# A change to a kernel

A Trainium2 kernel in Tile. Each change is traced through the code before it is run; then its result is given, and at the end why.

## The kernel

This version passes the check below.

~~~python
import math
from contextlib import ExitStack
import concourse.bass as bass
import concourse.tile as tile
from concourse import mybir
from concourse.bass import ds, ts
from concourse.masks import make_identity
from concourse._compat import with_exitstack
FP = mybir.dt.float32
I32 = mybir.dt.int32
AF = mybir.ActivationFunctionType
ALU = mybir.AluOpType
AX = mybir.AxisListType
PSUM = bass.MemoryType.PSUM
P = 128
BLK = 16
EPS = 1e-5
STEPS = 2.0**22
LEAST = 2.0**22 + 2.0
BELOW = 1.0 - 2.0**-22
@with_exitstack
def kernel_body(ctx: ExitStack, tc: tile.TileContext, x, wqT, bq, wkT, bk, wvT, bv, woT, bo,
                        w_gate, w_up, w_down, out):
    nc = tc.nc
    NB, S, D = x.shape
    DE = wqT.shape[1]
    FF = w_gate.shape[0]
    NT = NB * S // P
    GT = 8
    NG = NT // GT
    KD = D // P
    KE = DE // P
    NR = -(-FF // P)
    LAST = FF - (NR - 1) * P
    HALF = FF // 2
    SCALE = 1.0 / math.sqrt(D)
    const = ctx.enter_context(tc.tile_pool(name="const", bufs=1))
    x_g = x.rearrange("b s d -> (b s) d").rearrange("(g p j) d -> g p j d", p=P, j=GT)
    out_g = out.rearrange("b s d -> (b s) d").rearrange("(g p j) d -> g p j d", p=P, j=GT)
    def ffn_pools(phase, stack, side):
        xp = stack.enter_context(tc.tile_pool(name=f"f{phase}_x", bufs=1, side=side))
        return xp, stack.enter_context(tc.tile_pool(name=f"f{phase}_h", bufs=1, side=side))
    p_big = ctx.enter_context(tc.tile_pool(name="p_big", bufs=2, space=PSUM))
    p_t = ctx.enter_context(tc.tile_pool(name="p_t", bufs=2, space=PSUM))
    p_acc = ctx.enter_context(tc.tile_pool(name="p_acc", bufs=2, space=PSUM))
    small = ctx.enter_context(tc.tile_pool(name="small", bufs=2))
    ffn0 = ctx.enter_context(ExitStack())
    ffn0_pools = ffn_pools(0, ffn0, "right")
    prep = ctx.enter_context(ExitStack())
    wpool = prep.enter_context(tc.tile_pool(name="wprep", bufs=1, side="right"))
    xs = [const.tile([P, GT, D], FP, tag=f"x{g}", name=f"x{g}") for g in range(NG)]
    nc.scalar.dma_start(out=xs[0][:, 0:4, :], in_=x_g[0][:, 0:4, :])
    w_nat = []
    for name, w in (("gate", w_gate), ("up", w_up)):
        t = wpool.tile([P, NR, D], FP, tag=f"n_{name}", name=f"n_{name}")
        nc.gpsimd.memset(t[LAST:P, NR - 1, :], 0.0)
        nc.sync.dma_start(
            out=t[:, 0:NR - 1, :], in_=w[0:(NR - 1) * P, :].rearrange("(r p) k -> p r k", p=P)
        )
        nc.sync.dma_start(out=t[0:LAST, NR - 1, :], in_=w[(NR - 1) * P:FF, :])
        w_nat.append(t)
    wq_sb = wpool.tile([P, KD, DE], FP, tag="wq", name="wq_sb")
    wk_sb = wpool.tile([P, KD, DE], FP, tag="wk", name="wk_sb")
    wv_sb = wpool.tile([P, KD, DE], FP, tag="wv", name="wv_sb")
    wo_sb = wpool.tile([P, KE, D], FP, tag="wo", name="wo_sb")
    for t, w in ((wq_sb, wqT), (wk_sb, wkT), (wv_sb, wvT), (wo_sb, woT)):
        nc.sync.dma_start(out=t, in_=w.rearrange("(k p) e -> p k e", p=P))
    wd_nat = wpool.tile([P, KD, FF], FP, tag="n_down", name="n_down")
    nc.sync.dma_start(out=wd_nat, in_=w_down.rearrange("(r p) k -> p r k", p=P))
    nc.sync.dma_start(out=xs[0][:, 4:GT, :], in_=x_g[0][:, 4:GT, :])
    bq_sb = const.tile([P, KE], FP, tag="bq", name="bq_sb")
    bk_sb = const.tile([P, KE], FP, tag="bk", name="bk_sb")
    bv_sb = const.tile([P, KE], FP, tag="bv", name="bv_sb")
    bo_sb = wpool.tile([P, D], FP, tag="bo", name="bo_sb")
    nc.scalar.dma_start(out=bq_sb, in_=bq)
    nc.scalar.dma_start(out=bk_sb, in_=bk)
    nc.scalar.dma_start(out=bv_sb, in_=bv.rearrange("(c p) -> p c", p=P))
    nc.scalar.dma_start(out=bo_sb, in_=bo.partition_broadcast(P))
    for g in range(1, NG):
        nc.sync.dma_start(out=xs[g], in_=x_g[g])
    ident = const.tile([P, P], FP, tag="ident", name="ident")
    make_identity(nc, ident)
    ones = const.tile([P, P], FP, tag="ones", name="ones")
    nc.gpsimd.memset(ones, 1.0)
    tiny = const.tile([P, 1], FP, tag="tiny", name="tiny")
    nc.gpsimd.memset(tiny, 1e-12)
    wgu = const.tile([P, KD, 2 * FF], FP, tag="wgu", name="wgu")
    wd = const.tile([P, NR, D], FP, tag="wd", name="wd")
    wa = const.tile([P, KD, D], FP, tag="wa", name="wa")
    wvo = const.tile([P, KD, D], FP, tag="wvo", name="wvo")
    wkbq = const.tile([P, KD], FP, tag="wkbq", name="wkbq")
    wqbk = const.tile([P, D], FP, tag="wqbk", name="wqbk")
    bout = const.tile([P, D], FP, tag="bout", name="bout")
    bqbk = const.tile([P, 1], FP, tag="bqbk", name="bqbk")
    def quant(pool, y, n, tag, last, first=None):
        nb = n // BLK
        yb = y.rearrange("p (b k) -> p b k", k=BLK)
        scale = pool.tile([P, nb], FP, tag=f"{tag}_s", name=f"{tag}_s", bufs=2)
        nc.vector.tensor_reduce(scale, yb, AX.X, ALU.max, apply_absolute_value=True)
        nc.vector.scalar_tensor_tensor(scale, scale, 1.0 / 6.0, tiny.to_broadcast([P, nb]), ALU.mult, ALU.max)
        rec = pool.tile([P, nb], FP, tag=f"{tag}_r", name=f"{tag}_r", bufs=2)
        nc.vector.reciprocal(rec, scale)
        if first is None:
            nc.vector.scalar_tensor_tensor(
                yb, yb, BELOW, rec.unsqueeze(2).to_broadcast([P, nb, BLK]), ALU.mult, ALU.mult
            )
        else:
            nc.vector.scalar_tensor_tensor(rec, rec, BELOW, ones[:, 0:nb], ALU.mult, ALU.mult)
            first.tensor_tensor(yb, yb, rec.unsqueeze(2).to_broadcast([P, nb, BLK]), ALU.mult)
        m = pool.tile([P, n], FP, tag=f"{tag}_m", name=f"{tag}_m", bufs=2 if pool is wpool else 1)
        nc.scalar.activation(m, y, AF.Abs, scale=STEPS)
        nc.vector.scalar_tensor_tensor(y, m, LEAST, y, ALU.max, ALU.add)
        nc.vector.scalar_tensor_tensor(y, m, LEAST, y, ALU.max, ALU.subtract, reverse1=True)
        last.tensor_tensor(yb, yb, scale.unsqueeze(2).to_broadcast([P, nb, BLK]), ALU.mult)
    def normalise(pool, g, j0, n):
        mv = pool.tile([P, n, 2], FP, tag="mv", name=f"mv{g}_{j0}")
        for j in range(n):
            st = pool.tile([P, 6], FP, tag="bn", name=f"bn{g}_{j0 + j}")
            nc.vector.bn_stats(st, xs[g][:, j0 + j, :])
            nc.vector.bn_aggr(mv[:, j, :], st)
        var = pool.tile([P, n], FP, tag="var", name=f"var{g}_{j0}")
        nc.vector.tensor_scalar(var, mv[:, :, 1], EPS, None, ALU.add)
        sd = pool.tile([P, n], FP, tag="sd", name=f"sd{g}_{j0}")
        nc.scalar.activation(sd, var, AF.Sqrt)
        rstd = pool.tile([P, n], FP, tag="rstd", name=f"rstd{g}_{j0}")
        nc.vector.reciprocal(rstd, sd)
        nc.vector.tensor_tensor(sd, rstd, rstd, ALU.mult)
        nc.vector.tensor_tensor(sd, sd, var, ALU.mult)
        nc.vector.tensor_scalar(sd, sd, -0.5, 1.5, ALU.mult, ALU.add)
        nc.vector.tensor_tensor(rstd, rstd, sd, ALU.mult)
        shift = pool.tile([P, n], FP, tag="shift", name=f"shift{g}_{j0}")
        nc.vector.scalar_tensor_tensor(shift, mv[:, :, 0], -1.0, rstd, ALU.mult, ALU.mult)
        return j0, rstd, shift
    def normed(dst, g, j, stats):
        j0, rstd, shift = stats
        k = slice(j - j0, j - j0 + 1)
        nc.scalar.activation(dst, xs[g][:, j, :], AF.Identity, bias=shift[:, k], scale=rstd[:, k])
    n_bank = 0
    def bank(shape, name):
        nonlocal n_bank
        n_bank += 1
        pool, tag = ((p_t, "t"), (p_acc, "acc"))[n_bank % 2]
        return pool.tile(shape, FP, tag=tag, name=name)
    def chunk(r):
        return ds(min(r * P, FF - P), P)
    def gate_or_up(which):
        t = w_nat[which]
        quant(wpool, t.rearrange("p r k -> p (r k)"), NR * D, "qw", nc.gpsimd, nc.gpsimd)
        for kc in range(KD):
            for r0 in range(0, NR, 4):
                rs = range(r0, min(r0 + 4, NR))
                ps = bank([P, 4, P], f"wt{which}_{kc}_{r0}")
                for r in rs:
                    nc.tensor.transpose(ps[:, r - r0, :], t[:, r, ts(kc, P)], ident)
                n = min(FF - r0 * P, 4 * P)
                nc.scalar.copy(
                    wgu[:, kc, ds(which * FF + r0 * P, n)], ps.rearrange("p r k -> p (r k)")[:, 0:n]
                )
    def down():
        quant(wpool, wd_nat.rearrange("p r k -> p (r k)"), KD * FF, "qw", nc.gpsimd, nc.gpsimd)
        nc.gpsimd.memset(wd[0:P - LAST, NR - 1, :], 0.0)
        for ic in range(NR):
            ps = bank([P, KD, P], f"wtd{ic}")
            for r in range(KD):
                nc.tensor.transpose(ps[:, r, :], wd_nat[:, r, chunk(ic)], ident)
            p0 = 0 if ic < NR - 1 else P - LAST
            nc.scalar.copy(wd[p0:P, ic, :], ps.rearrange("p r k -> p (r k)")[p0:P, :])
    def fold():
        nat = {}
        for name, t in (("q", wq_sb), ("k", wk_sb), ("v", wv_sb)):
            e_sb = wpool.tile([P, KE, D], FP, tag=f"e_{name}", name=f"e_{name}")
            for c0 in range(0, KE, 2):
                ps = bank([P, 4, P], f"we_{name}{c0}")
                for c in range(2):
                    for kc in range(KD):
                        nc.tensor.transpose(ps[:, c * KD + kc, :], t[:, kc, ts(c0 + c, P)], ident)
                nc.scalar.copy(
                    e_sb[:, c0:c0 + 2, :].rearrange("p c d -> p (c d)"), ps.rearrange("p r k -> p (r k)")
                )
            nat[name] = e_sb
        for dst, left, right in ((wa, nat["q"], nat["k"]), (wvo, nat["v"], wo_sb)):
            for kc in range(KD):
                ps = bank([P, D], f"wm{kc}")
                for c in range(KE):
                    nc.tensor.matmul(
                        out=ps, lhsT=left[:, c, ts(kc, P)], rhs=right[:, c, :], start=(c == 0), stop=(c == KE - 1)
                    )
                nc.scalar.copy(dst[:, kc, :], ps)
        for kc in range(KD):
            ps = bank([P, 1], f"wb{kc}")
            for c in range(KE):
                nc.tensor.matmul(
                    out=ps, lhsT=nat["k"][:, c, ts(kc, P)], rhs=bq_sb[:, c:c + 1], start=(c == 0), stop=(c == KE - 1)
                )
            nc.scalar.copy(wkbq[:, kc:kc + 1], ps)
        for dst, row, right in ((wqbk, bk_sb, nat["q"]), (bout, bv_sb, wo_sb)):
            ps = bank([P, D], "wr")
            for c in range(KE):
                nc.tensor.matmul(
                    out=ps,
                    lhsT=row[:, c:c + 1].to_broadcast([P, P]),
                    rhs=right[:, c, :],
                    start=(c == 0),
                    stop=(c == KE - 1),
                )
            nc.scalar.copy(dst, ps)
        nc.gpsimd.tensor_tensor(bout, bout, bo_sb, ALU.add)
        bb = wpool.tile([P, KE], FP, tag="bb", name="bb")
        nc.gpsimd.tensor_tensor(bb, bq_sb, bk_sb, ALU.mult)
        ps = bank([P, KE], "wbb")
        nc.tensor.matmul(out=ps, lhsT=ones, rhs=bb, start=True, stop=True)
        nc.vector.tensor_reduce(bqbk, ps, AX.X, ALU.add)
    def ffn(phase, store, pools):
        XT = 4
        HT = 2
        xp, hp = pools
        stats = {}
        def inputs(i0):
            g, j0 = divmod(i0, GT)
            if i0 < GT:
                stats[g] = normalise(small, g, j0, XT)
            elif j0 == 0:
                stats[g] = normalise(small, g, 0, GT)
            xl = xp.tile([P, XT, D], FP, tag="xl", name=f"xl{phase}_{i0}")
            for u in range(XT):
                normed(xl[:, u, :], g, j0 + u, stats[g])
            quant(xp, xl.rearrange("p u d -> p (u d)"), XT * D, "qx", nc.gpsimd if i0 else nc.vector)
            xqT = xp.tile([P, XT, KD, P], FP, tag="xqT", name=f"xqT{phase}_{i0}", bufs=2)
            for u in range(0, XT, 2):
                ps = p_t.tile([P, 4, P], FP, tag="t", name=f"tx{phase}_{i0}_{u}")
                for v in range(2):
                    for kc in range(KD):
                        nc.tensor.transpose(ps[:, v * KD + kc, :], xl[:, u + v, ts(kc, P)], ident)
                nc.scalar.copy(
                    xqT[:, u:u + 2, :, :].rearrange("p u k t -> p (u k t)"), ps.rearrange("p r t -> p (r t)")
                )
            return xqT
        def products(i, xqT, h):
            halves = []
            for which in range(2):
                ps = p_big.tile([P, 2, 512], FP, tag="big", name=f"gu{phase}_{i}_{which}")
                for b2 in range(2):
                    for kc in range(KD):
                        nc.tensor.matmul(
                            out=ps[:, b2, 0:HALF],
                            lhsT=xqT[:, kc, :],
                            rhs=wgu[:, kc, ts(which * 2 + b2, HALF)],
                            start=(kc == 0),
                            stop=(kc == KD - 1),
                        )
                halves.append(ps[:, :, 0:HALF])
            gate, up = halves
            h = h.rearrange("p (c i) -> p c i", c=2)
            nc.scalar.activation(h, gate, AF.Silu)
            nc.vector.tensor_tensor(h, h, up, ALU.mult)
        def turn(i, hq):
            hqT = hp.tile([P, NR, P], FP, tag="hqT", name=f"hqT{phase}_{i}", bufs=2)
            for r0 in (0, 4):
                ps = p_t.tile([P, 4, P], FP, tag="t", name=f"th{phase}_{i}_{r0}")
                rs = range(r0, min(r0 + 4, NR))
                for r in rs:
                    nc.tensor.transpose(ps[:, r - r0, :], hq[:, chunk(r)], ident)
                nc.scalar.copy(hqT[:, r0:r0 + len(rs), :], ps[:, 0:len(rs), :])
            return i, hqT
        def back(i, hqT):
            g, j = divmod(i, GT)
            po = p_acc.tile([P, D], FP, tag="acc", name=f"po{phase}_{i}")
            for r in range(NR):
                nc.tensor.matmul(out=po, lhsT=hqT[:, r, :], rhs=wd[:, r, :], start=(r == 0), stop=(r == NR - 1))
            nc.vector.scalar_tensor_tensor(xs[g][:, j, :], po, 0.5, xs[g][:, j, :], ALU.mult, ALU.add)
            if store and i >= NT - HT:
                nc.sync.dma_start(out=out_g[g][:, j:j + 1, :], in_=xs[g][:, j:j + 1, :])
            elif store and j % 2 == 1:
                nc.sync.dma_start(out=out_g[g][:, j - 1:j + 1, :], in_=xs[g][:, j - 1:j + 1, :])
        units = [(i0, HT) for i0 in range(0, NT - HT, HT)] + [(i0, 1) for i0 in range(NT - HT, NT)]
        xqTs = {0: inputs(0)}
        yield
        pending = []
        turned = None
        for i0, n in units:
            if i0 % XT == 0 and i0 + XT < NT:
                xqTs[i0 + XT] = inputs(i0 + XT)
            h = hp.tile([P, n, FF], FP, tag="h", name=f"h{phase}_{i0}", bufs=3)
            x0 = i0 - i0 % XT
            for u in range(n):
                products(i0 + u, xqTs[x0][:, i0 + u - x0, :, :], h[:, u, :])
                if turned is not None:
                    back(*turned)
                turned = turn(*pending.pop(0)) if len(pending) > HT else None
                yield
            quant(hp, h.rearrange("p u i -> p (u i)"), n * FF, "qh", nc.gpsimd if n == HT else nc.vector)
            pending += [(i0 + u, h[:, u, :]) for u in range(n)]
        while turned is not None:
            following = turn(*pending.pop(0)) if pending else None
            back(*turned)
            turned = following
            yield
    tiles = S // P
    QG = 4
    Q = QG * P
    HQ = Q // 2
    NP = tiles // 2
    LAG = 2
    RING = NP // 2 + LAG
    groups = NT // QG
    class Batch:
        def __init__(self, b):
            self.b = b
            self.xT, self.xn, self.stats = {}, {}, {}
        def norm(self, dst, t):
            g, j = divmod(self.b * tiles + t, GT)
            if g not in self.stats:
                self.stats[g] = normalise(asmall, g, 0, GT)
            normed(dst, g, j, self.stats[g])
        def turned(self, p, kt):
            if p == 0:
                self.rc = asmall.tile([P, tiles], FP, tag="rc", name=f"rc{self.b}")
            nat = kt.tile([P, 2, D], FP, tag="nat", name=f"nat{self.b}_{p}", bufs=2)
            for v in range(2):
                self.norm(nat[:, v, :], 2 * p + v)
            ps = p_t.tile([P, KD, 2, P], FP, tag="t", name=f"txa{self.b}_{p}")
            for v in range(2):
                for kc in range(KD):
                    nc.tensor.transpose(ps[:, kc, v, :], nat[:, v, ts(kc, P)], ident)
            self.xT[p] = kt.tile([P, KD, 2, P], FP, tag="xT", name=f"xT{self.b}_{p}", bufs=NP)
            nc.scalar.copy(
                self.xT[p].rearrange("p c v t -> p (c v t)"), ps.rearrange("p c v t -> p (c v t)")
            )
            for v in range(2):
                own = kt.tile([P, D], FP, tag="own", name=f"own{self.b}_{p}_{v}")
                nc.vector.scalar_tensor_tensor(
                    own, nat[:, v, :], 1.0, wqbk, ALU.mult, ALU.mult, accum_out=self.rc[:, 2 * p + v:2 * p + v + 1]
                )
        def plain(self, p, kv):
            xn = kv.tile([P, 8, P], FP, tag="xn", name=f"xn{self.b}_{p}", bufs=NP)
            self.xn[p] = xn
            for v in range(2):
                self.norm(xn[:, 2 * v:2 * v + 2, :].rearrange("p c d -> p (c d)"), 2 * p + v)
            a11, a21, a12, a22, s1, s2, s3, s4 = (xn[:, k, :] for k in range(8))
            add = (nc.gpsimd if self.b else nc.vector).tensor_tensor
            add(s1, a21, a22, ALU.add)
            add(s3, a11, a21, ALU.subtract)
            add(s2, s1, a11, ALU.subtract)
            add(s4, a12, s2, ALU.subtract)
    def attention(batches, at, kt, late):
        class Group:
            pass
        def queries(gi):
            gr = Group()
            gr.i = gi
            b, k = divmod(gi, tiles // QG)
            gr.of = batches[b]
            gr.uT = kt.tile([P, KD, Q], FP, tag="uT", name=f"uT{gi}", bufs=2)
            for c in range(KD):
                ps = p_t.tile([P, 2, HQ], FP, tag="t", name=f"pu{gi}_{c}")
                for h in range(2):
                    for kc in range(KD):
                        nc.tensor.matmul(
                            out=ps[:, h, :],
                            lhsT=wa[:, kc, ts(c, P)],
                            rhs=gr.of.xT[2 * k + h][:, kc, :, :].rearrange("p v t -> p (v t)"),
                            start=(kc == 0),
                            stop=(kc == KD - 1),
                        )
                nc.scalar.activation(
                    gr.uT[:, c, :], ps.rearrange("p h q -> p (h q)"), AF.Identity, bias=wkbq[:, c:c + 1]
                )
            gr.rc = at.tile([P, QG], FP, tag="rc", name=f"rcg{gi}", bufs=2)
            nc.vector.tensor_scalar(gr.rc, gr.of.rc[:, ts(k, QG)], bqbk, None, ALU.add)
            gr.pieces = []
            return gr
        def scores(gr, s):
            n = gr.i * NP + s
            pool = at if n // RING % 2 == 0 else late["pool"]
            piece = pool.tile([P, 2, Q], FP, tag="st", name=f"st{gr.i}_{s}", bufs=RING)
            for v in range(2):
                ps = p_acc.tile([P, Q], FP, tag="acc", name=f"ps{gr.i}_{s}_{v}")
                for c in range(KD):
                    nc.tensor.matmul(
                        out=ps,
                        lhsT=gr.of.xT[s][:, c, v, :],
                        rhs=gr.uT[:, c, :],
                        start=(c == 0),
                        stop=(c == KD - 1),
                    )
                nc.scalar.copy(piece[:, v, :], ps)
                if s == 0 and v == 1:
                    gr.most = at.tile([P, Q], FP, tag="most", name=f"most{gr.i}")
                    nc.vector.tensor_tensor(gr.most, ps, piece[:, 0, :], ALU.max)
                elif s > 0:
                    nc.vector.tensor_tensor(gr.most, ps, gr.most, ALU.max)
            gr.pieces.append(piece)
        def peak(gr):
            pt = p_t.tile([P, QG, P], FP, tag="t", name=f"pm{gr.i}")
            for u in range(QG):
                nc.tensor.transpose(pt[:, u, :], gr.most[:, ts(u, P)], ident)
            gr.mx = at.tile([P, QG], FP, tag="mx", name=f"mx{gr.i}")
            nc.vector.tensor_reduce(gr.mx, pt, AX.X, ALU.max)
            nc.vector.tensor_tensor(gr.mx, gr.mx, gr.rc, ALU.add)
            nc.vector.tensor_tensor(gr.mx, gr.mx, gr.rc, ALU.subtract)
        def highest(gr):
            pt = p_t.tile([P, QG, P], FP, tag="t", name=f"pb{gr.i}")
            for u in range(QG):
                nc.tensor.transpose(pt[:, u, :], gr.mx[:, u:u + 1].to_broadcast([P, P]), ident)
            gr.top = late["pool"].tile([P, Q], FP, tag="top", name=f"top{gr.i}")
            nc.scalar.copy(gr.top, pt.rearrange("p u s -> p (u s)"))
        def weights(gr, s):
            piece = gr.pieces[s]
            nc.vector.tensor_tensor(piece, piece, gr.top.unsqueeze(1).to_broadcast([P, 2, Q]), ALU.subtract)
            nc.scalar.activation(piece, piece, AF.Exp, scale=SCALE)
            if s == 1:
                gr.sums = late["pool"].tile([P, 2, Q], FP, tag="sums", name=f"sums{gr.i}")
            if s > 0:
                nc.gpsimd.tensor_tensor(gr.sums, piece, gr.pieces[0] if s == 1 else gr.sums, ALU.add)
        def seven(gr):
            return gr.i < groups - 1
        def sums_of_weights(gr, s):
            piece = gr.pieces[s]
            t = late["pool"].tile([P, 4, HQ], FP, tag="tw", name=f"tw{gr.i}_{s}", bufs=2)
            nc.vector.tensor_tensor(
                t[:, 0:2, :], piece[:, :, HQ:Q], piece[:, 0, :].rearrange("p (h q) -> p h q", h=2), ALU.subtract
            )
            nc.vector.tensor_tensor(t[:, 2, :], piece[:, 1, HQ:Q], t[:, 0, :], ALU.subtract)
            nc.vector.tensor_tensor(t[:, 3, :], piece[:, 1, 0:HQ], t[:, 2, :], ALU.subtract)
            gr.t[s] = t
        def values(gr, s):
            xn, piece = gr.of.xn[s], gr.pieces[s]
            if not seven(gr):
                if s == 0:
                    gr.z = [p_acc.tile([P, Q], FP, tag="acc", name=f"z{gr.i}_{c}") for c in range(KD)]
                for v in range(2):
                    for c in range(KD):
                        nc.tensor.matmul(
                            out=gr.z[c],
                            lhsT=xn[:, 2 * v + c, :],
                            rhs=piece[:, v, :],
                            start=(s == 0 and v == 0),
                            stop=(s == NP - 1 and v == 1),
                        )
                return
            if s == 0:
                big = [p_big.tile([P, 2, 512], FP, tag="big", name=f"m{gr.i}_{k}") for k in range(2)]
                gr.m = [big[k // 4][:, k // 2 % 2, ds(k % 2 * HQ, HQ)] for k in range(7)]
            t = gr.t.pop(s)
            a11, a21, a12, a22, s1, s2, s3, s4 = (xn[:, k, :] for k in range(8))
            ahead = None
            for k, (left, right) in enumerate((
                (a11, piece[:, 0, 0:HQ]), (a12, piece[:, 1, 0:HQ]), (s4, piece[:, 1, HQ:Q]), (a22, t[:, 3, :]),
                (s1, t[:, 0, :]), (s2, t[:, 2, :]), (s3, t[:, 1, :]),
            )):
                first = s == 0 and k % 2 == 0
                last = s == NP - 1 and k in (1, 3, 5, 6)
                i = nc.tensor.matmul(out=gr.m[k], lhsT=left, rhs=right, start=first, stop=last)
                if s == 0 and k % 2 == 1:
                    tc.add_manual_dep(
                        i.ins, ahead.ins.name,
                        mybir.DependencyInfo(mybir.DependencyClass.NoSync, mybir.DependencyReason.DATA),
                        reason="flags of the bank",
                    )
                ahead = i
            del t
        def collect(gr):
            gr.zT = late["pool"].tile([P, KD, Q], FP, tag="zT", name=f"zT{gr.i}")
            if not seven(gr):
                for c in range(KD):
                    nc.scalar.copy(gr.zT[:, c, :], gr.z[c])
                return
            m1, m2, m3, m4, m5, m6, m7 = gr.m
            u = late["pool"].tile([P, 3, HQ], FP, tag="u", name=f"u{gr.i}")
            add = nc.vector.tensor_tensor
            nc.scalar.copy(u[:, 0, :], m1)
            add(u[:, 1, :], m6, u[:, 0, :], ALU.add)
            add(gr.zT[:, 0, 0:HQ], m2, u[:, 0, :], ALU.add)
            add(u[:, 2, :], m7, u[:, 1, :], ALU.add)
            add(u[:, 1, :], m5, u[:, 1, :], ALU.add)
            add(gr.zT[:, 1, 0:HQ], m4, u[:, 2, :], ALU.add)
            add(gr.zT[:, 0, HQ:Q], m3, u[:, 1, :], ALU.add)
            add(gr.zT[:, 1, HQ:Q], m5, u[:, 2, :], ALU.add)
        def totals(gr):
            one = late["pool"].tile([P, Q], FP, tag="top", name=f"all{gr.i}")
            nc.vector.tensor_tensor(one, gr.sums[:, 0, :], gr.sums[:, 1, :], ALU.add)
            pt = p_t.tile([P, QG, P], FP, tag="t", name=f"pl{gr.i}")
            for u in range(QG):
                nc.tensor.transpose(pt[:, u, :], one[:, ts(u, P)], ident)
            gr.rs = at.tile([P, QG], FP, tag="rs", name=f"rs{gr.i}", bufs=2)
            nc.vector.tensor_reduce(gr.rs, pt, AX.X, ALU.add)
            nc.vector.reciprocal(gr.rs, gr.rs)
        def close(gr):
            g, j = divmod(gr.i * QG, GT)
            xo = xs[g][:, j:j + QG, :]
            nc.gpsimd.tensor_tensor(xo, xo, bout.unsqueeze(1).to_broadcast([P, QG, D]), ALU.add)
            for u0 in range(0, QG, 2):
                po = p_t.tile([P, 2, D], FP, tag="t", name=f"poa{gr.i}_{u0}")
                for u in range(u0, u0 + 2):
                    for c in range(KD):
                        nc.tensor.matmul(
                            out=po[:, u - u0, :],
                            lhsT=gr.zT[:, c, ts(u, P)],
                            rhs=wvo[:, c, :],
                            start=(c == 0),
                            stop=(c == KD - 1),
                        )
                for u in range(u0, u0 + 2):
                    nc.vector.scalar_tensor_tensor(
                        xo[:, u, :], po[:, u - u0, :], gr.rs[:, u:u + 1], xo[:, u, :], ALU.mult, ALU.add
                    )
        todo = {0: queries(0)}
        closing = None
        for n in range(groups * NP + NP + LAG):
            gi, s = divmod(n, NP)
            if gi < groups:
                scores(todo[gi], s)
            if s == 0 and 0 < gi <= groups:
                todo[gi - 1].t = {}
                highest(todo[gi - 1])
                weights(todo[gi - 1], 0)
            if s + 1 < NP and 0 < gi <= groups:
                weights(todo[gi - 1], s + 1)
            if s == NP // 2 and gi + 1 < groups:
                todo[gi + 1] = queries(gi + 1)
            gv, sv = divmod(n + 1 - NP - LAG, NP)
            if 0 <= gv < groups and seven(todo[gv]):
                sums_of_weights(todo[gv], sv)
            if n >= NP + LAG:
                gv, sv = divmod(n - NP - LAG, NP)
                values(todo[gv], sv)
                if closing is not None:
                    totals(closing)
                    close(closing)
                    closing = None
                if sv == NP - 1:
                    closing = todo.pop(gv)
                    collect(closing)
            if s == NP - 1 and gi < groups:
                peak(todo[gi])
            yield
        totals(closing)
        close(closing)
    fold()
    stage = ffn(0, False, ffn0_pools)
    next(stage)
    gate_or_up(0)
    gate_or_up(1)
    next(stage)
    down()
    next(stage)
    prep.close()
    asmall = ctx.enter_context(tc.tile_pool(name="asmall", bufs=2, side="left"))
    at = ctx.enter_context(tc.tile_pool(name="at", bufs=1, side="left"))
    kt_stack = ctx.enter_context(ExitStack())
    kt = kt_stack.enter_context(tc.tile_pool(name="kt", bufs=1, side="left"))
    late = {}
    batches = [Batch(b) for b in range(NB)]
    att = attention(batches, at, kt, late)
    begun = 0
    done = 0
    for n, _ in enumerate(stage):
        if n >= tiles + 4 and begun < NP:
            batches[0].turned(begun, kt)
            begun += 1
        if n >= NT - 2:
            next(att)
            done += 1
    ffn0.close()
    late["pool"] = ctx.enter_context(tc.tile_pool(name="late", bufs=1, side="right"))
    per = tiles // QG * NP
    plain = [(done + p, 0, p) for p in range(NP)] + [(per + LAG + p + 1, 1, p) for p in range(NP)]
    stage = None
    for _ in att:
        done += 1
        p = done - (per - NP + 1)
        if NB > 1 and 0 <= p < NP:
            batches[1].turned(p, kt)
        for when, b, p in plain:
            if when == done - 1:
                batches[b].plain(p, late["pool"])
        if done == groups * NP:
            kt_stack.close()
            stage = ffn(1, True, ffn_pools(1, ctx, "left"))
            next(stage)
        elif done > groups * NP + LAG:
            next(stage)
    for _ in stage:
        pass
def kernel(L0_attn_hidden_states, L0_attn_Wq, L0_attn_bq, L0_attn_Wk, L0_attn_bk, L0_attn_Wv, L0_attn_bv,
           L0_attn_Wo, L0_attn_bo, L0_ffn_w_gate, L0_ffn_w_up, L0_ffn_w_down):
    import numpy as _np
    import concourse.bacc as _bacc
    from concourse.bass_utils import run_bass_kernel_spmd as _run
    def columns(v):
        return _np.asarray(v).reshape(-1, P).T
    given = {
        "x": L0_attn_hidden_states,
        "wqT": _np.asarray(L0_attn_Wq).T,
        "bq": columns(L0_attn_bq),
        "wkT": _np.asarray(L0_attn_Wk).T,
        "bk": columns(L0_attn_bk),
        "wvT": _np.asarray(L0_attn_Wv).T,
        "bv": L0_attn_bv,
        "woT": _np.asarray(L0_attn_Wo).T,
        "bo": L0_attn_bo,
        "w_gate": L0_ffn_w_gate,
        "w_up": L0_ffn_w_up,
        "w_down": L0_ffn_w_down,
    }
    nc = _bacc.Bacc("TRN2", target_bir_lowering=False, num_devices=1)
    arrays, args = {}, []
    for name, a in given.items():
        a = _np.ascontiguousarray(a)
        arrays[f"in_{name}_dram"] = a
        args.append(nc.dram_tensor(f"in_{name}_dram", a.shape, mybir.dt.from_np(a.dtype), kind="ExternalInput").ap())
    shape = _np.asarray(L0_attn_hidden_states).shape
    args.append(nc.dram_tensor("out_0_dram", shape, FP, kind="ExternalOutput").ap())
    with tile.TileContext(nc) as tc:
        kernel_body(tc, *args)
    r = _run(nc, [arrays], core_ids=[0])
    return r.results[0]["out_0_dram"]
~~~

## The check

Each version is built for the chip and then run in the instruction-level simulator with its race detector on. The run must end, and the outputs must be finite and agree with the reference within bounds. A version can fail by a data race, a semaphore race, a deadlock, NaN or inf, wrong values, a read of memory that it has not written, or a refusal by the build. The simulator fills memory that was never written with NaN and refuses most reads of bytes that still belong to an earlier tile. Tile gives a tile its slot at its first write; tiles of one tag take their slots in the order in which the code first writes them, while other ready work may be reordered; a deadlock over slots is found when the kernel is built.

## Change 1, to the kernel above

~~~diff
--- before.py
+++ after.py
@@ -1,5 +1,5 @@
 import math
-from contextlib import ExitStack
+from contextlib import ExitStack, nullcontext
 import concourse.bass as bass
 import concourse.tile as tile
 from concourse import mybir
@@ -386,10 +386,11 @@
                 nc.scalar.copy(piece[:, v, :], ps)
                 if s == 0 and v == 1:
                     gr.most = at.tile([P, Q], FP, tag="most", name=f"most{gr.i}")
-                    nc.vector.tensor_tensor(gr.most, ps, piece[:, 0, :], ALU.max)
+                    seen = nc.vector.tensor_tensor(gr.most, ps, piece[:, 0, :], ALU.max)
                 elif s > 0:
-                    nc.vector.tensor_tensor(gr.most, ps, gr.most, ALU.max)
+                    seen = nc.vector.tensor_tensor(gr.most, ps, gr.most, ALU.max)
             gr.pieces.append(piece)
+            return seen
         def peak(gr):
             pt = p_t.tile([P, QG, P], FP, tag="t", name=f"pm{gr.i}")
             for u in range(QG):
@@ -504,36 +505,38 @@
                     nc.vector.scalar_tensor_tensor(
                         xo[:, u, :], po[:, u - u0, :], gr.rs[:, u:u + 1], xo[:, u, :], ALU.mult, ALU.add
                     )
+        def behind(seen):
+            return tc.issue_after(seen) if seen is not None else nullcontext()
         todo = {0: queries(0)}
         closing = None
         for n in range(groups * NP + NP + LAG):
             gi, s = divmod(n, NP)
-            if gi < groups:
-                scores(todo[gi], s)
-            if s == 0 and 0 < gi <= groups:
-                todo[gi - 1].t = {}
-                highest(todo[gi - 1])
-                weights(todo[gi - 1], 0)
-            if s + 1 < NP and 0 < gi <= groups:
-                weights(todo[gi - 1], s + 1)
-            if s == NP // 2 and gi + 1 < groups:
-                todo[gi + 1] = queries(gi + 1)
-            gv, sv = divmod(n + 1 - NP - LAG, NP)
-            if 0 <= gv < groups and seven(todo[gv]):
-                sums_of_weights(todo[gv], sv)
-            if n >= NP + LAG:
-                gv, sv = divmod(n - NP - LAG, NP)
-                values(todo[gv], sv)
-                if closing is not None:
-                    totals(closing)
-                    close(closing)
-                    closing = None
-                if sv == NP - 1:
-                    closing = todo.pop(gv)
-                    collect(closing)
-            if s == NP - 1 and gi < groups:
-                peak(todo[gi])
-            yield
+            seen = scores(todo[gi], s).ins if gi < groups else None
+            with behind(seen):
+                if s == 0 and 0 < gi <= groups:
+                    todo[gi - 1].t = {}
+                    highest(todo[gi - 1])
+                    weights(todo[gi - 1], 0)
+                if s + 1 < NP and 0 < gi <= groups:
+                    weights(todo[gi - 1], s + 1)
+                if s == NP // 2 and gi + 1 < groups:
+                    todo[gi + 1] = queries(gi + 1)
+                gv, sv = divmod(n + 1 - NP - LAG, NP)
+                if 0 <= gv < groups and seven(todo[gv]):
+                    sums_of_weights(todo[gv], sv)
+                if n >= NP + LAG:
+                    gv, sv = divmod(n - NP - LAG, NP)
+                    values(todo[gv], sv)
+                    if closing is not None:
+                        totals(closing)
+                        close(closing)
+                        closing = None
+                    if sv == NP - 1:
+                        closing = todo.pop(gv)
+                        collect(closing)
+                if s == NP - 1 and gi < groups:
+                    peak(todo[gi])
+            yield seen
         totals(closing)
         close(closing)
     fold()
@@ -566,14 +569,15 @@
     per = tiles // QG * NP
     plain = [(done + p, 0, p) for p in range(NP)] + [(per + LAG + p + 1, 1, p) for p in range(NP)]
     stage = None
-    for _ in att:
+    for seen in att:
         done += 1
         p = done - (per - NP + 1)
-        if NB > 1 and 0 <= p < NP:
-            batches[1].turned(p, kt)
-        for when, b, p in plain:
-            if when == done - 1:
-                batches[b].plain(p, late["pool"])
+        with tc.issue_after(seen) if seen is not None else nullcontext():
+            if NB > 1 and 0 <= p < NP:
+                batches[1].turned(p, kt)
+            for when, b, p in plain:
+                if when == done - 1:
+                    batches[b].plain(p, late["pool"])
         if done == groups * NP:
             kt_stack.close()
             stage = ffn(1, True, ffn_pools(1, ctx, "left"))
~~~

### Trace

1. The diff in order.
   - The import gains `nullcontext`.
   - `scores` binds each max on Vector to `seen` and returns the last one. It touches `gr.most` and the "acc" PSUM tiles, with unchanged operands.
   - `behind(seen)` opens `tc.issue_after(seen)` or an empty context.
   - The rest of an attention iteration moves under `with behind(seen)`. The pools involved are `late` ("top", "sums", "st", "tw", "u", "zT"), `at`, `p_t` and `p_big`. The generator now yields `seen`.
   - The driver wraps `batches[1].turned` and `plain` in the same kind of block.
   - No shape, index, tag or `bufs` changes.

2. Can `seen` be unbound or of the wrong kind? At s=0, v=0 binds nothing, but v=1 binds it; at s>0 both trips bind it. The value is the Vector max, and `.ins` is taken from it just as `i.ins` is from a matmul. For gi >= groups the value is None and the context is empty. The block is left before `yield seen`, so no context stays open across the generator. This closes.

3. What do the new edges do? Every Vector instruction in the rest of iteration n goes behind the last max of `scores` for n. These are NoSync edges on one engine, and they remove no data wait. They can only hurt if the max itself waits, through slots, for one of the Vector instructions held behind it. Slot waits must therefore be followed.

4. S is not printed, so the possible values of NP are bounded first. In `ffn`, four entries are pending and one is turned after the last product, so the closing loop yields 5 times. The total is 1 + NT + 5 yields. Three `next(stage)` calls precede the enumeration, so its trips number NT+3, n = 0..NT+2. The condition `n >= NT - 2` holds on 5 of them, which run attention trips 0..4 before `late["pool"]` exists. Trip 4 must use `at`, so RING = NP//2+2 >= 5 and NP >= 6. Then tiles >= 12 and groups >= 3. NP=8 is taken for the numbers: RING=6, with at least four groups.

5. Ring of "st". Pieces 0..5 are in `at`, 6..11 in `late`, 12..17 in `at`, 18..23 in `late`. Piece 20 is the ninth "st" tile in `late`, so it needs three of 6..11 released. Pieces 6 and 7 belong to group 0, and their last reads are in `values` at n=16 and n=17. The third must come from 8..11, all of group 1. `values(1,0)` stands at n=18, before n=20 in the code, so program order alone looks safe. Another reader of piece 8 is on GpSimd: `nc.gpsimd.tensor_tensor(gr.sums, piece, gr.pieces[0] if s == 1 else gr.sums, ALU.add)`.

6. When can that add run? `sums` has the pool's `bufs=1`. For group 1 its first write is in `weights(1,1)` at n=16. The previous holder, sums of group 0, is still to be read by `totals(closing)`: `nc.vector.tensor_tensor(one, gr.sums[:, 0, :], gr.sums[:, 1, :], ALU.add)`. `collect(0)` is at n=17, so `totals(0)` is at n=18. Thus the first sums add of group 1 waits for an instruction that the code writes later. Pieces 8, 9, 10 and 11 all feed this chain of adds, so none of them is released before it.

7. When can `totals(0)` write `one`? It is a "top" tile of `late`, also `bufs=1`. `highest(1)` writes top1 at n=16, and `all0` is first written at n=18. Tiles of one tag are first written in code order, so `all0` must follow top1 and wait for its release. The last reader of top1 is the Vector subtract in `weights(1,7)`. With `weights(todo[gi - 1], s + 1)`, that is at n=22, s=6. This too is a wait on a later instruction.

8. Did the earlier code get through this? Subtracts of `weights(1,5)`, `(1,6)` and `(1,7)` work on pieces 13, 14, 15 and read top1. They do not need piece 20, nor the sums. The scheduler could issue them ahead of the stalled work of n=18 and n=20. Top1 was then released, `all0` written, sums0 released, the GpSimd adds run, and piece 8 freed. The freedom to reorder Vector work carried this path.

9. Does the new edge leave that freedom? At n=20, `seen` is the last max of `scores(2, 4)`, which reads a PSUM tile after `nc.scalar.copy(piece[:, v, :], ps)` of the same call. Is it really held by the piece? With two "acc" slots, the v=0 PSUM tile is read by the copy into piece 20. The v=1 max could be thought independent, since at s>0 it reads only `ps` and `gr.most`, not the piece. For n=20 alone the two slots could hold both PSUM tiles, the matmuls could run, and the max could pass while both copies wait. Step 5 therefore does not yet block `seen(20)`.

10. Correction carried on to n=21. The two "acc" tiles of n=20 stay held, since `nc.scalar.copy(piece[:, v, :], ps)` still has to read each. The first PSUM tile of `scores(2,5)` then has no slot, so neither max of n=21 can run. `weights(1,6)` at n=21 is behind `seen(21)`, and `weights(1,7)` at n=22 is behind `seen(22)`, which needs the same slots.

11. The circle, link by link: subtract of `weights(1,7)` → `seen(22)` → "acc" tile → copy of n=20 → a slot for piece 20 → release of one of pieces 8..11 → group 1's first sums add → sums0 released by `one` of `totals(0)` → top1 released → subtract of `weights(1,7)`. Every link is a data dependence, a slot wait or the new edge. Could an extra slot break it? "top" and "sums" have one each, "acc" two, "st" six in this pool.

12. Does it hold for the other NP? Piece 2NP+4 wants the slot of piece NP, and `weights(1,NP-1)` stands at 3NP-2. For NP=8 that is 20 against 22. At NP=6 it is 16 against 16, where the held subtract would be at the same trip and the max of step 9 could escape. NP=6 has tiles=12 and one batch of 12 does not divide into GT=8 groups neatly; `tiles` a multiple of 8 fits the `Batch` grouping, and that gives NP=8 or more.

13. Remaining places. The driver's blocks hold `turned` and `plain` behind an earlier max. xT of batch 1 takes slots whose last score reads are already written in the code, and xn slots likewise. No bytes, flags or operands change, so no race or wrong value is suggested. The `tc.add_manual_dep` between first matmuls of a bank remains.

14. Forecast: the builder should meet a circle of slot waits around n=18..22, caused by holding the weight subtracts behind later scores. It does not depend on timing, so deadlock comes before anything else.

Verdict before the run: it deadlocks (chance of passing: 12 in 100).

### Result

The version deadlocked.

~~~text
DeadlockException: Deadlock detected!
Tile sums1_2536 (needed by I-2537, InstTensorTensor from kernel.py::415) is waiting for a slot of tag 'sums' of pool 'late' (bufs=1); all of that tag's slots are held by sums0_2286.
Tile all0_2611 (needed by I-2612, InstTensorTensor from kernel.py::482) is waiting for a slot of tag 'top' of pool 'late' (bufs=1); all of that tag's slots are held by top1_2530.
Tile st2_4_2661 (needed by I-2665, InstTensorCopy from kernel.py::386) is waiting for a slot of tag 'st' of pool 'late' (bufs=6); all of that tag's slots are held by st1_0_2264, st1_1_2295, st1_2_2320, st1_3_2354, st2_2_2584, st2_3_2636.
Tile ps2_5_0_2702 (needed by I-2703, InstMatmult from kernel.py::379) is waiting for a slot of tag 'acc' of pool 'p_acc' (bufs=2); all of that tag's slots are held by ps2_4_0_2662, ps2_4_1_2667.
If the tiles on a line above must be live at the same time, raise bufs= for their tag or give some of them another tag.
  line 618, in kernel: with tile.TileContext(nc) as tc:
~~~

## Trying a fix

Step 11 gives this circle: st2_4 lacks a slot, ps2_5_0 waits behind ps2_4_0 and ps2_4_1, while sums1, all0 and top1 close it through the held subtracts. A repair must free only the `weights` calls; extra buffers would need SBUF space not shown here.

~~~diff
--- before.py
+++ after.py
@@ -513,11 +513,11 @@
             gi, s = divmod(n, NP)
             seen = scores(todo[gi], s).ins if gi < groups else None
+            if s == 0 and 0 < gi <= groups:
+                todo[gi - 1].t = {}
+                highest(todo[gi - 1])
+                weights(todo[gi - 1], 0)
+            if s + 1 < NP and 0 < gi <= groups:
+                weights(todo[gi - 1], s + 1)
             with behind(seen):
-                if s == 0 and 0 < gi <= groups:
-                    todo[gi - 1].t = {}
-                    highest(todo[gi - 1])
-                    weights(todo[gi - 1], 0)
-                if s + 1 < NP and 0 < gi <= groups:
-                    weights(todo[gi - 1], s + 1)
                 if s == NP // 2 and gi + 1 < groups:
                     todo[gi + 1] = queries(gi + 1)
~~~

The subtract of `weights(1, 7)` can again precede the scores of n=20, so top1, sums0 and then piece 8 are released. The edge on the held addition of `totals(0)` puts it only behind the max of n=18, whose piece reuses an already finished slot of group 0. Code order, buffers and space are unchanged. The remaining risk is a second circle through "tw", "big" or `p_t`; their held Vector readers stand before the scores that need them. Chance of passing: 88 in 100.

The patched version passed the check.

The run confirms that holding the subtracts closed the circle; it tested no other placement, and the patched version was not run on a chip. "A repair must free only the `weights` calls" is too strong: another tag for `one` would also cut a link, and the patch also moves `highest`, which has no Vector instruction. The fault is cured. Given up is the order of the `weights` subtracts behind `scores`; the rest stays held.

## Why change 1 failed

Two rules decide the case. Tiles of one tag are first written in code order, as the check states, and tag "top" has one slot, so `all` of a group must wait for the release of the next group's `top`. `tc.issue_after` adds an edge from each instruction traced in its block on the engine of `seen`, here Vector. Before the change the same slot waits existed, but the subtracts could be issued ahead of the blocked maxes.

On a chip. The build stops while the instructions are being ordered, so no program exists and nothing reaches a chip.

The trace in hindsight. Step 9 is false where it lets the max of n=20 pass while the copies wait. Tile serializes any two engines' accesses to one PSUM bank within a tensor, so each max waits for the `nc.scalar.copy` written before it on the same `ps`, and `seen(20)` is already blocked by piece 20. The same holds for the escape that step 12 grants to NP=6. The circle of step 11 stands without that claim. Steps 6, 7, 10 and 11 decided it. The message confirms the assumed NP: with `bufs=6` as RING, NP//2 + 2 = 6 gives NP = 8 or 9, and NP = 8 makes `st2_4` piece 20. It also confirms step 10, since `ps2_5_0` waits while both tiles of `ps2_4` are held. Step 4's bound of NP >= 6 recounts correctly; the value 8 and step 12's dismissal of NP=6 were guesses, since S is not printed. Step 1's list of pools leaves out `kt`, where `queries` writes `uT`, and `p_acc`, where the last group's `gr.z` lies; neither `uT` nor `gr.z` is in the circle.

To carry over. When an edge such as `issue_after` pins an engine's later work behind an earlier instruction, follow each tag whose slots are released by that work, whatever its `bufs`, and check whether the earlier instruction itself waits, through slots or data, on that release.
